# A change to a kernel

A Trainium2 kernel in raw Bass. Each change is traced through the code before it is run; then its result is given, and at the end why.

## The inputs

From the reference program:

~~~python
kernel_name = 'mk_cond_resid_d1_seqx_r2_6301cc'
_drawn_inputs = setup_inputs
def setup_inputs(seed: int=0):
    np.random.seed(seed)
    _w = jnp.asarray
    def _rec_inputs():
        import jax
        import jax.numpy as jnp
        _rk = jax.random.key(seed)
        x = -0.0002928 + 1 * jax.random.normal(jax.random.fold_in(_rk, 1), (8, 512, 512), jnp.float32)
        _lenS = 512 - jax.random.randint(jax.random.fold_in(_rk, 7), (8,), 0, max(1, 512 // 4) + 1, jnp.int32)
        _lenS2 = 512 - jax.random.randint(jax.random.fold_in(_rk, 8), (8,), 0, max(1, 512 // 4) + 1, jnp.int32)
        cond_1024 = 0.0061147 + 1.02565 * jax.random.normal(jax.random.fold_in(_rk, 11), (8, 512), jnp.float32)
        return (x, cond_1024)
    x, cond_1024 = _rec_inputs()
    def _L0_cond_setup():
        import jax, jax.numpy as jnp
        import numpy as np
        D_MODEL = 512
        NUM_HEADS = 16
        HEAD_DIM = D_MODEL // NUM_HEADS
        def _split_heads(t):
            B, S, _ = t.shape
            return t.reshape(B, S, NUM_HEADS, HEAD_DIM).transpose(0, 2, 1, 3)
        key = jax.random.key(seed)
        ks = jax.random.split(key, 8)
        B, S = (4, 512)
        scale = 1.0 / np.sqrt(D_MODEL)
        return {'x': jax.random.normal(ks[0], (B, S, D_MODEL), jnp.float32), 'tokens': jax.random.normal(ks[1], (B, 1, D_MODEL), jnp.float32), 'Wq': jax.random.normal(ks[2], (D_MODEL, D_MODEL), jnp.float32) * scale, 'bq': jnp.zeros((D_MODEL,), jnp.float32), 'Wk': jax.random.normal(ks[3], (D_MODEL, D_MODEL), jnp.float32) * scale, 'bk': jnp.zeros((D_MODEL,), jnp.float32), 'Wv': jax.random.normal(ks[4], (D_MODEL, D_MODEL), jnp.float32) * scale, 'bv': jnp.zeros((D_MODEL,), jnp.float32)}
    _L0_cond_all = _L0_cond_setup()
    _L0_cond_in = {k: v for k, v in _L0_cond_all.items() if k in ('Wq', 'bq', 'Wk', 'bk', 'Wv', 'bv')}
    del _L0_cond_all
    return {'x': x, 'cond_1024': cond_1024, 'L0_cond_Wq': _L0_cond_in['Wq'], 'L0_cond_bq': _L0_cond_in['bq'], 'L0_cond_Wk': _L0_cond_in['Wk'], 'L0_cond_bk': _L0_cond_in['bk'], 'L0_cond_Wv': _L0_cond_in['Wv'], 'L0_cond_bv': _L0_cond_in['bv']}
def setup_inputs(seed=0):
    import zlib
    import numpy as np
    out = dict(_drawn_inputs(seed))
    spreads = {'L0_cond_bq': (0.0, 0.38), 'L0_cond_bk': (0.0, 0.8), 'L0_cond_bv': (0.0, 0.1)}
    factors = {}
    for name, (base, spread) in spreads.items():
        noise = np.random.default_rng([zlib.crc32(name.encode()), seed]).standard_normal(out[name].shape)
        drawn = base * np.exp(spread * noise) if base else spread * noise
        out[name] = jnp.asarray(drawn.astype(out[name].dtype))
    for name, factor in factors.items():
        out[name] = (out[name] * factor).astype(out[name].dtype)
    return out
~~~

## The kernel

This version passes the check below. Parts that the changes do not touch are left out, as marked.

~~~python
from contextlib import ExitStack
import concourse.bass as bass
from concourse import mybir
F32 = mybir.dt.float32
F32R = mybir.dt.float32r
ALU = mybir.AluOpType
ACT = mybir.ActivationFunctionType
AXX = mybir.AxisListType.X
P = 128
B, S, D = 8, 512, 512
H, HD = 16, 32
KC = D // P
G = B * KC
NSLOT = 3
NB = 2
SLOTS = 16
SCALE = float(HD) ** -0.5
FIN = 4
NCHUNK = 6
RING_END = 25
HALF = S // 2
WARM, V_AHEAD, Q_LO_BEHIND, OPENING = 4, 8, 22, 25
FIRST_ORDER = ((0, 0, 6), (1, 0, 3), (0, 6, 12), (1, 3, 12))
FIRST_MAXIMA = (0, 1, 1, 1, 2, 1, 1, 1, 1, 1, 1, 1, 1, 1, 1, 1)
MAX_LEAD = 9
FIRST_PROJ = (1, 2, 3, 3, 3, 3, 3, 2, 2, 2, 2, 2, 2, 2, 2, 2)
PROJ = ((1, 1, 2, 2, 3, 3, 3, 3, 3, 3, 3, 2, 2, 2, 2, 1),
        (3, 3, 3, 3, 4, 4, 4, 2, 2, 2, 1, 1, 1, 1, 1, 1),
        (3, 3, 3, 3, 3, 3, 3, 3, 2, 2, 1, 1, 1, 1, 2, 2))
VALUES_AT, TOTALS_BEHIND = 1, 1
LONG_AT, LONG_BEHIND = (1, 9), (0, 3)
TURN_AT = 8
V_AT, Q_HI_AT, K_HI_AT = (6, 4, 4), (10, 7, 8), (16, 16, 16)
X_COND_AT, X_AT = 2, 4
Q_LO_AT, K_LO_AT = (11, 7, 9), (17, 17, 17)
FINISH_AT = 1
SUMS_AT = ((4, 6), (6, 8), (7, 9))
EARLY = 7
MAXIMA = ((1, 1, 1, 2, 1, 0, 2, 0, 1, 1, 1, 1, 2, 1, 0, 2),
          (1, 1, 2, 1, 1, 1, 0, 2, 0, 2, 0, 2, 1, 1, 1, 1),
          (1, 2, 2, 2, 0, 2, 0, 2, 0, 1, 1, 2, 1, 1, 1, 1),
          (1, 1, 1, 1, 2, 0, 0, 1, 0, 2, 1, 1, 0, 2, 1, 1),
          (1, 0, 1, 1, 1, 1, 1, 1, 0, 1, 1, 0, 1, 0, 0, 1),
          (1, 1, 0, 1, 1, 1, 0, 1, 1, 1, 0, 0, 0, 0, 0, 0))
LATE = (("q", 28), ("k", 28), ("q", 29), ("k", 29), ("q", 30), ("k", 30), ("q", 31), ("k", 31),
        ("v", 28), ("v", 29), ("v", 30), ("v", 31))
LATE_PROJ = ((1, 0, 3, 4, 4, 3, 3, 3, 0, 4, 1, 2, 3, 1, 2, 4),
             (0, 0, 4, 0, 4, 4, 1, 5, 1, 3, 1, 3, 2, 1, 1, 1),
             (2, 1, 5, 2, 4, 3, 2, 4, 4, 0, 3, 3, 1, 2, 1, 1),
             (1, 0, 1, 2, 4, 1, 5, 3, 1, 3, 2, 1, 2, 3, 1, 1),
             (1, 2, 1, 2, 0, 0, 0, 0, 0, 0, 0, 0, 0, 0, 0, 0))
LATE_HI = ((4, 10), (15, 22), (31, 34), (39, 43))
LATE_LO = ((5, 13), (16, 24), (32, 34), (40, 47))
LATE_V = (50, 57, 67, 69)
END_VALUES_AT = ((5, 13), (15,), (3, 7))
END_TURN_AT = 5
END_SUMS_AT = 11
POOL_ADDS = 2
END_BANKS = ((1, 7, 3), (2, 12, 4))
LAST_EARLY = (0, 1)
LAST_ORDER = (0, 2, 3)
def cond_attention(nc, xT, condT, wqT, wkT, wvT, biasT, outT):
    with ExitStack() as ctx:
        def sb(name, shape, dt=F32):
            return ctx.enter_context(nc.sbuf_tensor(name, shape, dt))
        def sem(name):
            return ctx.enter_context(nc.semaphore(name))
# ... lines 68 to 70 left out
        A = sb("A", [P, 4, S])
        room = nc.sbuf_base
        sb("weights", [P, 6, KC, D])
        after = room + 4 * 4 * KC * D
# ... lines 75 to 83 left out
        V = sb("V", [P, 2, KC, D])
        xr = sb("xr", [P, 2, S])
        hi = sb("hi", [P, 2, S], F32R)
        lo = sb("lo", [P, 2, S], F32R)
        res = sb("res", [P, 2, S])
        rr = sb("rr", [P, S])
        rc = sb("rc", [P, 2, 16])
        mf = sb("mf", [P, 2, 16])
        mx = sb("mx", [P, 2, 32], F32R)
        mt = sb("mt", [P, 2, 32])
        ones = sb("ones", [P, HD])
        cond = sb("cond", [P, KC, B])
        cT = sb("cT", [P, KC, 32])
        sel = sb("sel", [P, 32])
        part_sums = sb("part_sums", [P, 2, 4, 16])
        bqk = sb("bqk", [P, 3, KC])
        b2 = sb("b2", [P, 2, KC])
        vb = sb("vb", [P, KC, B])
        bank = [ctx.enter_context(nc.psum_tensor(f"bank{i}", [P, 512], F32)) for i in range(8)]
        MXB = bank[0:2]
        STB = bank[2:4]
        OB = bank[4:6]
        RB = bank[6:8]
        d_c = sem("d_c")
        d_b = sem("d_b")
        d_w = [[sem(f"d_w{i}{kc}") for kc in range(KC)] for i in range(3)]
        d_x0 = [sem(f"d_x0{kc}") for kc in range(KC)]
        d_x = [sem(f"d_x{i}") for i in range(2)]
        d_st = [[sem(f"d_st{i}{qk}") for qk in range(2)] for i in range(NSLOT + 1)]
        d_mr = [sem(f"d_mr{i}") for i in range(2)]
        d_ks = sem("d_ks")
        d_res = sem("d_res")
        d_res_last = sem("d_res_last")
        d_out = [sem(f"d_out{i}") for i in range(2)]
        p_sel = sem("p_sel")
        p_ks = sem("p_ks")
        p_cT = sem("p_cT")
        p_w = sem("p_w")
        p_x = sem("p_x")
        p_mh = sem("p_mh")
        p_ml = sem("p_ml")
        p_a = sem("p_a")
        a_tc = sem("a_tc")
        a_w = sem("a_w")
        a_wv = sem("a_wv")
        a_x = sem("a_x")
        a_xc = sem("a_xc")
        a_hi = sem("a_hi")
        a_v = sem("a_v")
        a_e = sem("a_e")
        v_c = sem("v_c")
        v_z = sem("v_z")
        v_b2 = sem("v_b2")
        v_vb = sem("v_vb")
        v_w = sem("v_w")
        v_x = sem("v_x")
        v_lo = sem("v_lo")
        v_mx = sem("v_mx")
        v_mt = sem("v_mt")
        v_s = sem("v_s")
        v_f = sem("v_f")
        v_a = sem("v_a")
# ... lines 146 to 156 left out
        t_pv = sem("t_pv")
        t_l = sem("t_l")
        wdram = [wqT, wkT, wvT]
        wraw = [Pt[:, 0, :, :], Pt[:, 1, :, :], V[:, 1, :, :]]
        xraw = Pt[:, 3, :, :]
        turns = {}
        AHEAD = {("q", 1): STB[0], ("k", 1): STB[1]}
        def ring_bank(use):
            return AHEAD[use] if use in AHEAD else RB[turns[use] % NB]
        def freed(use):
            kind, g = use
            return {"q": (v_lo, 2 * g + 1), "k": (v_lo, 2 * g + 2), "v": (a_v, g + 1)}[kind]
        def v_bank():
            return ring_bank(("v", G - 1))
        def other_bank():
            return ring_bank(("v", G - 2))
# ... lines 173 to 182 left out
        def st_bank(u):
            return (STB + [v_bank(), MXB[1]])[st_bank_of[u]] if u >= SLOTS * (G - 3) else STB[st_bank_of[u]]
        def o_bank(g):
            return {G - 3: other_bank(), G - 2: OB[1], G - 1: OB[0]}[g] if g >= G - 3 else OB[g % 2]
        def sums_bank(g):
            return MXB[0] if g == G - 2 else o_bank(G - 3)
        def hi_part(qk, g):
            return A[:, qk, :].bitcast(F32R) if g == 1 else hi[:, qk, :]
        def lo_part(qk, g):
            return A[:, 2 + qk, :].bitcast(F32R) if g == 1 else lo[:, qk, :]
        def parts_before(g):
            return {0: None, 1: None, 2: 0}.get(g, g - 1)
        def stack_home(g):
            if g < G - 4:
                return g % NSLOT, g // NSLOT + 1
            return (NSLOT, 1) if g == G - 4 else ((g - 4) % NSLOT, (g - 4) // NSLOT + 2)
        def stack_before(g):
            return g - NSLOT if g < G - 4 else g - 4
        def stack_landed(e, qk, g):
            home, n = stack_home(g)
            e.wait_ge(d_st[home][qk], 16 * (3 * n + (n - 1 if qk == 0 else 0)))
        def stacked(qk, g):
            home, _ = stack_home(g)
            return (Xh, Xl)[qk][:, 0, :, :] if home == NSLOT else (Qs, Ks)[qk][:, home, :, :]
        def k_by_act(qk, g):
            return qk == 1 and 3 <= g < G - 4 and (g - 2) % 3 > 0
        def maxima_at(t, n):
            return FIRST_MAXIMA[n] if t == 0 else 1 if t < G - EARLY else MAXIMA[t - (G - EARLY)][n] if t < G - 1 else 0
        def in_ring(g, kc):
            return KC * (g - 1 if g == G - 2 else g) + kc
        def exponentials(g, kc):
            return Pt2[:, kc, :, :] if g in (G - 3, G - 1) else Pt[:, in_ring(g, kc) % NCHUNK, :, :]
        def added_up(g):
            return {G - 4: V[:, 0, :, :], G - 3: A2[:, :, :], G - 1: V[:, 0, :, :]}.get(g, A[:, :, :])
        def res_rows(g):
            i = g - (G - 4)
            return (hi, lo)[i // 2][:, i % 2, :].bitcast(F32) if i >= 0 else res[:, g % 2, :]
        def out_rows(g):
            return ends[:, g - (G - 4), :] if g >= G - 4 else res[:, g % 2, :]
        def st_unit(g, kc, j):
            return SLOTS * g + 4 * kc + j + 1
        def finish_of(t):
            if t >= RING_END:
                return (t - 2,)
            return {0: (t - 2,), 1: (t - 2, t - 1), 2: ()}[t % 3] if t >= 3 else {1: (0,)}.get(t, ())
        def burst_slot(t):
            return VALUES_AT if t >= RING_END else (LONG_AT[0], LONG_AT[1], None)[t % 3]
        def sums_at(t):
            return SUMS_AT[0 if t >= RING_END else t % 3]
        def burst_of(t):
            if t >= RING_END:
                return [(t - 1, kc) for kc in range(KC)]
            first = {0: KC * t - 6, 1: KC * t - 4}[t % 3]
            return [divmod(i, KC) for i in range(first, first + NCHUNK)]
        def finished(g, i):
            return FIN * g + i
        def due(t, n, at, ahead, first=0):
            g = t - at // SLOTS + ahead
            return g if n == at % SLOTS and first <= g < G else None
        def projected(t, n, at, late_at):
            for g in (t + 3, t + 2):
                if 3 <= g < G - 4 and SLOTS * (g - 3) + at[(g - 3) % 3] == SLOTS * t + n:
                    return g
            for g, slot in enumerate(late_at, G - 4):
                if SLOTS * (G - EARLY) + slot == SLOTS * t + n:
                    return g
            return None
        def tensor_program(e):
            order = []
            def take(use):
                if use in AHEAD:
                    return ring_bank(use)
                turns[use] = len(order)
                order.append(use)
                if len(order) > NB:
                    e.wait_ge(*freed(order[-1 - NB]))
                return ring_bank(use)
            def x_wait(b, kc):
                if b == 0:
                    e.wait_ge(v_x, kc + 1)
                else:
                    e.wait_ge(p_x, KC * (b - 1) + kc + 1)
# ... lines 265 to 283 left out
            def weights_wait(qk, c, i):
                if i == 0:
                    e.wait_ge(a_w, 2 * c + qk + 1)
                elif i == 2 and c < 2:
                    e.wait_ge(v_w, 2 * c + qk + 1)
                elif i == 2:
                    e.wait_ge(p_w, KC + 2 * (c - 2) + qk + 1)
            def warm_up():
                e.wait_ge(v_c, 1)
                for i in range(WARM):
                    e.matmul(MXB[0][:, 0:256], res[:, 0, 0:P], res[:, 0, 0:256], start=True, stop=True)
            def condition():
                e.wait_ge(p_cT, 1)
                for kc in range(KC):
                    e.wait_ge(d_w[2][kc], 16)
                for kc in range(KC):
                    m = e.matmul(OB[1][32 * kc:32 * kc + 32, :], cT[:, kc, :], wraw[2][:, kc, :], start=True, stop=True)
                m.then_inc(t_tc, 1)
            def condition_sum(bk):
                e.wait_ge(p_sel, 5)
                e.wait_ge(a_tc, 1)
                for c in range(KC):
                    for j in range(4):
                        m = e.matmul(bk[32 * j:32 * j + 32, 32 + c * B:32 + (c + 1) * B],
                                     rr[:, c * P + 32 * j:c * P + 32 * j + 32], sel[:, 0:B], start=True, stop=True)
                m.then_inc(t_vb, 1)
# ... lines 310 to 324 left out
            def project(kind, g, n):
                if kind == "v":
                    project_v(g, n)
                else:
                    project_qk("qk".index(kind), g, n)
# ... lines 330 to 363 left out
            def values(g, chunks):
# ... lines 365 to 371 left out
                        e.wait_ge(v_f, finished(g - 2, FIN))
                if g == 1 and 0 in chunks:
                    e.wait_ge(v_vb, 1)
                for kc in chunks:
                    if c == 0:
                        e.wait_ge(a_v, KC * b + kc + 1)
                    e.wait_ge(a_e, st_unit(g, kc, 3))
                    for j in range(4):
                        h = 4 * c + j
                        m = e.matmul(o_bank(g)[32 * j:32 * j + 32, :], V[:, b % 2, kc, h * HD:(h + 1) * HD],
                                     exponentials(g, kc)[:, j, :], start=(kc == 0), stop=(kc == KC - 1))
                    m.then_inc(t_pv, 1)
            def totals(g, bk):
                e.wait_ge(v_s, 2 * (g + 1))
                for j in range(4):
                    m = e.matmul(bk[32 * j:32 * j + 32, 0:16], sel[:, :], part_sums[:, g % 2, j, :],
                                 start=True, stop=True)
                m.then_inc(t_l, 1)
            def end_totals(g):
                e.wait_ge(v_mx, SLOTS * G)
                e.wait_ge(v_f, finished(g - 1, 1))
                totals(g, MXB[0])
            def last_sums(g, parts):
                for kc in parts:
                    if kc == 0:
                        if g == G - 1:
                            e.wait_ge(v_f, finished(G - 3, FIN))
                            e.wait_ge(v_a, 1)
                        else:
                            e.wait_ge(v_f, finished(G - 3, 1))
                            e.wait_ge(p_a, 3 * g + POOL_ADDS)
                    else:
                        e.wait_ge(a_e, st_unit(g, kc, 3))
                    for j in range(4):
                        m = e.matmul(sums_bank(g)[32 * j:32 * j + 32, :], ones[:, :],
                                     added_up(g)[:, j, :] if kc == 0 else exponentials(g, kc)[:, j, :],
                                     start=(kc == 0), stop=(kc == KC - 1))
                if KC - 1 in parts:
                    m.then_inc(t_l, 1)
            warm_up()
            for qk, n0, n1 in FIRST_ORDER:
                for n in range(n0, n1):
                    project_qk(qk, 0, n)
            for qk in (0, 1):
                for n in range(12):
                    project_qk(qk, 1, n)
            condition()
            first = [(k, g, n) for k, g in (("v", 0), ("v", 1), ("v", 2), ("q", 2), ("k", 2)) for n in range(12)]
            for k, g, n in first[:V_AHEAD]:
                project(k, g, n)
            done = V_AHEAD
            for u in range(OPENING):
                maxima(u)
                for k, g, n in first[done:done + 2]:
                    project(k, g, n)
                done += 2
            for k, g, n in first[done:]:
                project(k, g, n)
            u, held = OPENING, None
            for t in range(G):
                i = t - (G - 3)
# ... lines 433 to 438 left out
                for n in range(SLOTS):
                    scores(t, n)
                    count = 0
                    if t < G - EARLY:
                        count = (PROJ[t % 3] if t else FIRST_PROJ)[n]
                    elif t < G - 2:
                        count = LATE_PROJ[t - (G - EARLY)][n]
# ... lines 446 to 484 left out
                    if t == G - 1 and n == END_SUMS_AT:
                        values(G - 1, LAST_EARLY)
                        last_sums(G - 2, (0,) + tuple(range(POOL_ADDS + 1, KC)))
            last_sums(G - 1, LAST_ORDER)
            values(G - 1, tuple(range(len(LAST_EARLY), KC)))
        def scalar_program(e):
            def w_hi(qk, c):
                e.wait_ge(d_w[qk][c], 16)
                e.activation(Wh[:, qk, c, :], wraw[qk][:, c, :], ACT.Copy).then_inc(a_w, 1)
            def wv_hi(kc):
                e.wait_ge(d_w[2][kc], 16)
                e.activation(Wvh[:, kc, :], wraw[2][:, kc, :], ACT.Copy).then_inc(a_wv, 1)
            def x0_hi(kc):
                e.wait_ge(d_x0[kc], 16)
                e.activation(Xh[:, 0, kc, :], xraw[:, kc, :], ACT.Identity, bias=cond[:, kc, 0:1]).then_inc(a_x, 1)
            def x_cond(b, kc):
                n = KC * (b - 1) + kc
                x = xr[:, n % 2, :]
                e.wait_ge(d_x[n % 2], 16 * (n // 2 + 1))
                e.activation(x, x, ACT.Identity, bias=cond[:, kc, b:b + 1]).then_inc(a_xc, 1)
            def x_hi(b, kc):
                n = KC * (b - 1) + kc
                e.wait_ge(a_xc, n + 1)
                if b >= 2 and kc == 0:
                    e.wait_ge(t_pj, 2 * KC * (b - 1))
                    e.wait_ge(t_vj, KC * (b - 1))
                e.activation(Xh[:, b % 2, kc, :], xr[:, n % 2, :], ACT.Copy).then_inc(a_x, 1)
            def copy_part():
                e.wait_ge(t_tc, 1)
                e.activation(rr[:, :], OB[1][:, :], ACT.Copy).then_inc(a_tc, 1)
            def qk_hi(qk, g):
                b, c = divmod(g, KC)
                e.wait_ge(t_pj, 2 * g + qk + 1)
                if qk == 0 and g == 0:
                    e.wait_ge(v_b2, 1)
                if (before := parts_before(g)) is not None:
                    stack_landed(e, qk, before)
                e.activation(hi_part(qk, g), ring_bank(("qk"[qk], g))[:, :], ACT.Identity,
                             bias=b2[:, qk, c:c + 1]).then_inc(a_hi, 1)
            def stack_k_hi(g):
                sl, _ = stack_home(g)
                e.wait_ge(t_st, SLOTS * (stack_before(g) + 1))
                e.wait_ge(a_hi, 2 * g + 2)
                for r in (0, 2):
                    e.dma_start(stacked(1, g)[r:96:3, :, :].bitcast(F32),
                                hi_part(1, g).bitcast(F32)).then_inc(d_st[sl][1], 16)
            def v_copy(g):
                b, c = divmod(g, KC)
                e.wait_ge(t_vj, g + 1)
                if b >= 2 and c == 0:
                    e.wait_ge(t_pv, KC * KC * (b - 1))
                e.activation(V[:, b % 2, c, :], ring_bank(("v", g))[:, :], ACT.Copy).then_inc(a_v, 1)
            def exps(g, n):
                kc, j = divmod(n, 4)
                u = SLOTS * g + n
                if n == 0 and g == G - 3:
                    e.wait_ge(t_pj, 2 * G)
                elif j == 0 and g == G - 1:
                    e.wait_ge(t_pv, KC * (G - 3) + kc + 1)
                    e.wait_ge(p_a, 3 * (G - 3) + max(kc, 1))
                elif j == 0 and g != G - 3 and in_ring(g, kc) >= NCHUNK:
                    before, k = divmod(in_ring(g, kc) - NCHUNK, KC)
                    e.wait_ge(t_pv, KC * before + k + 1)
                    e.wait_ge(p_a, 3 * before + max(k, 1))
                if g == 0 and j == 3 and kc < 2:
                    e.wait_ge(p_w, KC + 3 + kc)
                e.wait_ge(t_st, u + 1)
                e.activation(exponentials(g, kc)[:, j, :], st_bank(u)[:, :], ACT.Exp, scale=SCALE).then_inc(a_e, 1)
            e.dma_start(cond[:, :, :], condT).then_inc(d_c, 16)
            e.wait_ge(v_c, 1)
            e.activation(rc[:, 0, :], res[:, 0, 0:16], ACT.Copy)
            e.wait_ge(d_c, 16)
            x0_hi(0)
            w_hi(0, 0)
            x0_hi(1)
            w_hi(1, 0)
            x0_hi(2)
            x0_hi(3)
            w_hi(0, 1)
            qk_hi(0, 0)
            w_hi(1, 1)
            wv_hi(0)
            qk_hi(1, 0)
            for kc in range(1, KC):
                wv_hi(kc)
            qk_hi(0, 1)
            qk_hi(1, 1)
            copy_part()
            w_hi(0, 2)
            w_hi(1, 2)
            v_copy(0)
            for kc in (0, 1):
                x_cond(1, kc)
                x_hi(1, kc)
# ... lines 579 to 590 left out
            for t in range(G):
                for n in range(SLOTS):
                    exps(t, n)
                    if (g := projected(t, n, V_AT, LATE_V)) is not None:
                        v_copy(g)
                    if (g := due(t, n, X_COND_AT, 3, 3)) is not None and g + KC < G:
                        x_cond(g // KC + 1, g % KC)
                    if (g := due(t, n, X_AT, 3, 3)) is not None and g + KC < G:
                        x_hi(g // KC + 1, g % KC)
                    if (g := projected(t, n, Q_HI_AT, [at[0] for at in LATE_HI])) is not None:
                        qk_hi(0, g)
                    if (g := projected(t, n, K_HI_AT, [at[1] for at in LATE_HI])) is not None:
                        qk_hi(1, g)
                        if k_by_act(1, g):
                            stack_k_hi(g)
            g = G - 1
            b, c = divmod(g, KC)
            half = res_rows(g)[:, 0:HALF]
            e.wait_ge(d_res_last, 64)
            e.activation(half, half, ACT.Identity, bias=vb[:, c, b:b + 1]).then_inc(a_rb, 1)
            e.wait_ge(p_h, 1)
            e.dma_start(outT[b, c * P:(c + 1) * P, 0:HALF], out_rows(g)[:, 0:HALF]).then_inc(d_out[g % 2], 16)
        def vector_program(e):
            def w_lo(qk, c):
                e.wait_ge(a_w, 2 * c + qk + 1)
                e.tensor_tensor(Wl[:, qk, c, :], wraw[qk][:, c, :], Wh[:, qk, c, :].bitcast(F32),
                                ALU.subtract).then_inc(v_w, 1)
            def x0_lo(kc):
                e.wait_ge(a_x, kc + 1)
                e.scalar_tensor_tensor(Xl[:, 0, kc, :], xraw[:, kc, :], cond[:, kc, 0:1], Xh[:, 0, kc, :].bitcast(F32),
                                       ALU.add, ALU.subtract).then_inc(v_x, 1)
            def no_maxima(sl):
                e.memset(Qs[96:128, sl, :, :].bitcast(F32), 0.0).then_inc(v_z, 1)
            def value_bias(bk):
                e.wait_ge(t_vb, 1)
                e.tensor_tensor(vb[:, :, :], bqk[:, 2, :].unsqueeze(2).to_broadcast([P, KC, B]),
                                bk[:, 32:32 + KC * B].rearrange("p (c b) -> p c b", b=B), ALU.subtract).then_inc(v_vb, 1)
            def qk_lo(qk, g):
                b, c = divmod(g, KC)
                if qk == 0 and g == 0:
                    e.wait_ge(v_b2, 1)
                e.wait_ge(a_hi, 2 * g + qk + 1)
                if (before := parts_before(g)) is not None:
                    stack_landed(e, qk, before)
                e.scalar_tensor_tensor(lo_part(qk, g), ring_bank(("qk"[qk], g))[:, :], b2[:, qk, c:c + 1],
                                       hi_part(qk, g).bitcast(F32), ALU.add, ALU.subtract).then_inc(v_lo, 1)
            def row_maxima(u):
                g, m = divmod(u, SLOTS)
                qc, j = divmod(m, 4)
                if m == 0 and g >= 2:
                    e.wait_ge(p_ml, g - 1)
                if m == 0 and g == G - 1:
                    e.wait_ge(a_v, G - 1)
                to = other_bank() if g == G - 1 else mf[:, g % 2, :]
                e.wait_ge(t_mx, u + 1)
                e.reduce_max(to[:, 4 * j + qc:4 * j + qc + 1], MXB[u % 2][:, :], AXX).then_inc(v_mx, 1)
            def last_parts():
                e.wait_ge(v_mx, SLOTS * G)
                e.wait_ge(v_mt, G - 2)
                m, g = other_bank()[:, 0:16], G - 1
                e.tensor_copy(mx[:, g % 2, 0:16], m).then_inc(v_mh, 1)
                e.wait_ge(v_mh, 1)
                e.tensor_tensor(mx[:, g % 2, 16:32], m, mx[:, g % 2, 0:16].bitcast(F32),
                                ALU.subtract).then_inc(v_ml, 1)
            def maxima_turned(g):
                if g < G - 1:
                    e.wait_ge(p_ml, g + 1)
                else:
                    e.wait_ge(v_ml, 1)
                if g >= 2:
                    e.wait_ge(d_mr[g % 2], 64 * (g // 2))
                e.transpose(mt[:, g % 2, :], mx[:, g % 2, :].bitcast(F32)).then_inc(v_mt, 1)
            def key_sums(g, i):
                if i == 0:
                    e.wait_ge(p_a, 3 * (g + 1))
                    if g >= 2:
                        e.wait_ge(t_l, g - 1)
                e.tensor_reduce(part_sums[:, g % 2, 2 * i:2 * i + 2, :].rearrange("p j n -> p (j n)"),
                                added_up(g)[:, 2 * i:2 * i + 2, :].rearrange("p j (n i) -> p (j n) i", i=32), AXX, ALU.add,
                                apply_transpose=True).then_inc(v_s, 1)
            def sums_inverted(g, bk):
                e.wait_ge(t_l, g + 1)
                if finished(g, 1) > 1:
                    e.wait_ge(v_f, finished(g, 1) - 1)
                e.reciprocal(rc[:, g % 2, :], bk[:, 0:16]).then_inc(v_f, 1)
            def last_sums_inverted(g):
                e.wait_ge(t_l, g + 1)
                e.wait_ge(v_f, finished(g - 1, FIN))
                e.transpose(rr[:, :], sums_bank(g)[:, :]).then_inc(v_s, 1)
                e.wait_ge(v_s, g + G - 1)
                e.reciprocal(rc[:, g % 2, :], rr[:, :].rearrange("p (n i) -> p n i", i=32)[:, :, 0]).then_inc(v_f, 1)
            def add_first():
                e.wait_ge(v_s, 2 * (G - 3))
                e.wait_ge(a_e, st_unit(G - 1, 1, 3))
                e.tensor_tensor(added_up(G - 1), Pt2[:, 0, :, :], Pt2[:, 1, :, :], ALU.add).then_inc(v_a, 1)
            def inverse_turned(g):
                e.wait_ge(v_f, finished(g, 2) - 1)
                e.transpose(rr[:, :].rearrange("p (n i) -> p n i", i=32),
                            rc[:, g % 2, :].unsqueeze(2).to_broadcast([P, 16, 32])).then_inc(v_f, 1)
            def normalised(g):
                O = o_bank(g)
                e.wait_ge(v_f, finished(g, 3) - 1)
                e.wait_ge(t_pv, KC * (g + 1))
                e.tensor_tensor(O[:, :], O[:, :], rr[:, :], ALU.mult).then_inc(v_f, 1)
            def added(g):
                O = o_bank(g)
                b, c = divmod(g, KC)
                e.wait_ge(v_f, finished(g, 4) - 1)
                if g == 0:
                    e.wait_ge(v_vb, 1)
                if g < G - 4:
                    e.wait_ge(d_res, 16 * (g + 1))
                else:
                    e.wait_ge(d_res_last, 64)
                e.scalar_tensor_tensor(out_rows(g), O[:, :], vb[:, c, b:b + 1], res_rows(g),
                                       ALU.add, ALU.add).then_inc(v_f, 1)
            def last_finished():
                g = G - 1
                O, out = o_bank(g), out_rows(g)
                b, c = divmod(g, KC)
                e.wait_ge(v_f, finished(g, 2))
                e.wait_ge(t_pv, KC * (g + 1))
                e.tensor_tensor(out[:, 0:HALF], O[:, 0:HALF], rr[:, 0:HALF], ALU.mult).then_inc(v_h, 1)
                e.tensor_tensor(O[:, HALF:S], O[:, HALF:S], rr[:, HALF:S], ALU.mult).then_inc(v_f, 1)
                e.wait_ge(v_f, finished(g, 3))
                e.wait_ge(d_res_last, 64)
                e.scalar_tensor_tensor(out[:, HALF:S], O[:, HALF:S], vb[:, c, b:b + 1], res_rows(g)[:, HALF:S],
                                       ALU.add, ALU.add).then_inc(v_f, 1)
            e.memset(res[:, 0, 0:256], 0.0).then_inc(v_c, 1)
            e.memset(cT[:, :, :], 0.0).then_inc(v_c, 1)
            e.memset(ones[:, :], 1.0).then_inc(v_c, 1)
            no_maxima(0)
            e.wait_ge(d_c, 16)
            x0_lo(0)
            w_lo(0, 0)
            x0_lo(1)
            w_lo(1, 0)
            x0_lo(2)
            x0_lo(3)
            e.wait_ge(d_b, 16)
            e.tensor_tensor(b2[:, :, :], bqk[:, 0:2, :], bqk[:, 0:2, :], ALU.add).then_inc(v_b2, 1)
            w_lo(0, 1)
            qk_lo(0, 0)
# ... lines 734 to 747 left out
            for t in range(G - 1):
                for n in range(SLOTS):
# ... lines 750 to 752 left out
                    if t < G - 2 and len(finish_of(t)) != 2 and (g := due(t, n, TURN_AT if t < G - 3 else END_TURN_AT, 1, 1)) is not None:
                        maxima_turned(g)
                    if (g := projected(t, n, Q_LO_AT, [at[0] for at in LATE_LO])) is not None:
                        qk_lo(0, g)
                    if (t, n) == (1, burst_slot(1)):
                        value_bias(OB[1])
                    if t < G - 3 and n == burst_slot(t):
                        for g in finish_of(t):
# ... lines 761 to 764 left out
                            if g + 2 == t and len(finish_of(t)) == 2:
                                maxima_turned(t + 1)
                    if (g := projected(t, n, K_LO_AT, [at[1] for at in LATE_LO])) is not None:
                        qk_lo(1, g)
                    if t < G - 3 and (g := due(t, n, sums_at(t)[0], -1)) is not None:
# ... lines 770 to 772 left out
            def finish(g):
                sums_inverted(g, MXB[0])
                inverse_turned(g)
                normalised(g)
                added(g)
# ... lines 778 to 794 left out
        def pool_program(e):
            def w_lo(c):
                for qk in (0, 1):
                    e.wait_ge(a_w, 2 * c + qk + 1)
                    e.tensor_tensor(Wl[:, qk, c, :], wraw[qk][:, c, :], Wh[:, qk, c, :].bitcast(F32),
                                    ALU.subtract).then_inc(p_w, 1)
            def x_lo(b, kc):
                n = KC * (b - 1) + kc
                e.wait_ge(a_x, KC + n + 1)
                e.tensor_tensor(Xl[:, b % 2, kc, :], xr[:, n % 2, :], Xh[:, b % 2, kc, :].bitcast(F32),
                                ALU.subtract).then_inc(p_x, 1)
            def parts(g):
                e.wait_ge(v_mx, SLOTS * (g + 1))
                if g >= 2:
                    e.wait_ge(v_mt, g - 1)
                e.tensor_copy(mx[:, g % 2, 0:16], mf[:, g % 2, :]).then_inc(p_mh, 1)
                e.wait_ge(p_mh, g + 1)
                e.tensor_tensor(mx[:, g % 2, 16:32], mf[:, g % 2, :], mx[:, g % 2, 0:16].bitcast(F32),
                                ALU.subtract).then_inc(p_ml, 1)
            def add(g, kc):
                if kc == 1 and g == 0:
                    for qk in (0, 1):
                        e.wait_ge(d_st[1][qk], 16 * 3)
                if kc == 1 and g == G - 4:
                    e.wait_ge(t_pv, KC * (G - KC))
                elif kc == 1 and g == G - 3:
                    e.wait_ge(t_vj, G)
                elif kc == 1 and g == G - 2:
                    e.wait_ge(v_s, 2 * (G - 4))
                elif kc == 1 and g >= 1:
                    e.wait_ge(v_s, 2 * g)
                if kc > 1:
                    e.wait_ge(p_a, 3 * g + kc - 1)
                e.wait_ge(a_e, st_unit(g, kc, 3))
                sums = added_up(g)
                e.tensor_tensor(sums, exponentials(g, 0) if kc == 1 else sums, exponentials(g, kc), ALU.add).then_inc(p_a, 1)
            e.memset(sel[:, :], 0.0).then_inc(p_sel, 1)
            for j in range(4):
                e.wait_ge(p_sel, j + 1)
                e.affine_select(out=sel[:, :], in_=sel[:, :], compare_op=ALU.not_equal, fill=1.0, base=-32 * j,
                                pattern=[[-1, 32]], channel_multiplier=1).then_inc(p_sel, 1)
            e.wait_ge(p_sel, 5)
            for sl in range(NSLOT):
                e.memset(Ks[96:128, sl, :, :].bitcast(F32), -1.0).then_inc(p_ks, 1)
            e.wait_ge(p_ks, NSLOT)
            e.wait_ge(d_c, 16)
            e.wait_ge(v_c, 2)
            e.tensor_copy(cT[:, :, 0:B], cond[:, :, :]).then_inc(p_cT, 1)
            for kc in range(KC):
                e.wait_ge(a_wv, kc + 1)
                e.tensor_tensor(Wvl[:, kc, :], wraw[2][:, kc, :], Wvh[:, kc, :].bitcast(F32),
                                ALU.subtract).then_inc(p_w, 1)
            w_lo(2)
            x_lo(1, 0)
            x_lo(1, 1)
            parts(0)
            w_lo(3)
            x_lo(1, 2)
            for t in range(G - 3):
                if t >= 1:
                    add(t - 1, 3)
                b, kc = divmod(t + 3, KC)
                if b + 1 < B:
                    x_lo(b + 1, kc)
                parts(t + 1)
                add(t, 1)
                add(t, 2)
            parts(G - 2)
            add(G - 4, 3)
            add(G - 3, 1)
            add(G - 3, 2)
            add(G - 3, 3)
            for kc in range(1, POOL_ADDS + 1):
                add(G - 2, kc)
            half = out_rows(G - 1)[:, 0:HALF]
            e.wait_ge(a_rb, 1)
            e.wait_ge(v_h, 1)
            e.tensor_tensor(half, half, res_rows(G - 1)[:, 0:HALF], ALU.add).then_inc(p_h, 1)
        def sync_program(e):
            def w(i, n):
                e.dma_start(wraw[i][:, n, :], wdram[i][n]).then_inc(d_w[i][n], 16)
            def load_x0(kc):
                e.dma_start(xraw[:, kc, :], xT[0, kc * P:(kc + 1) * P, :]).then_inc(d_x0[kc], 16)
            def stack(qk, g):
                sl, _ = stack_home(g)
                dst = stacked(qk, g)
                if g >= NSLOT and g != G - 4 and qk == 0:
                    e.wait_ge(t_st, SLOTS * (stack_before(g) + 1))
                if g >= NSLOT and g != G - 4 and qk == 0:
                    e.dma_start(dst[96:98, :, :].bitcast(F32),
                                dst[98:100, :, :].bitcast(F32)).then_inc(d_st[sl][qk], 16)
                for r in ((0, 1), (0, 2))[qk] if not k_by_act(qk, g) else ():
                    e.wait_ge(a_hi, 2 * g + qk + 1)
                    e.dma_start(dst[r:96:3, :, :].bitcast(F32),
                                hi_part(qk, g).bitcast(F32)).then_inc(d_st[sl][qk], 16)
                e.wait_ge(v_lo, 2 * g + qk + 1)
                r = (2, 1)[qk]
                e.dma_start(dst[r:96:3, :, :].bitcast(F32),
                            lo_part(qk, g).bitcast(F32)).then_inc(d_st[sl][qk], 16)
            def maxima_rows(g):
                if g >= NSLOT and g != G - 4:
                    e.wait_ge(t_st, SLOTS * (stack_before(g) + 1))
                e.wait_ge(v_mt, g + 1)
                rows = stacked(0, g)[96:98, :, :].rearrange("h j (q a i) -> h (j q) a i", a=4, i=32)
                for a in range(4 if g > 0 else 2):
                    e.dma_start(rows[:, :, a, :].bitcast(F32),
                                mt[32 * a:32 * a + 32, g % 2, :]).then_inc(d_mr[g % 2], 16)
            def load_x(b, kc):
                n = KC * (b - 1) + kc
                if n >= 2:
                    e.wait_ge(p_x, n - 1)
                e.dma_start(xr[:, n % 2, :], xT[b, kc * P:(kc + 1) * P, :]).then_inc(d_x[n % 2], 16)
            def load_res(g):
                b, c = divmod(g, KC)
                if g >= G - 4:
                    for qk in (0, 1):
                        stack_landed(e, qk, G - 1)
                elif g >= 2:
                    e.wait_ge(d_out[g % 2], 16 * (g // 2))
                e.dma_start(res_rows(g), xT[b, c * P:(c + 1) * P, :]).then_inc(d_res if g < G - 4 else d_res_last, 16)
            def store(g):
                b, c = divmod(g, KC)
                e.wait_ge(v_f, finished(g, FIN))
                e.dma_start(outT[b, c * P:(c + 1) * P, :], out_rows(g)).then_inc(d_out[g % 2], 16)
            def rows_loaded(t):
                if t > RING_END:
                    return (t - 2,)
                return {0: (), 1: (t - 1,), 2: (t - 1, t)}[t % 3] if t < RING_END - 1 else ()
            load_x0(0)
            w(0, 0)
            load_x0(1)
            w(1, 0)
            load_x0(2)
            load_x0(3)
            e.dma_start(bqk[:, :, :], biasT).then_inc(d_b, 16)
            w(0, 1)
            w(1, 1)
            for n in range(KC):
                w(2, n)
            stack(0, 0)
            stack(1, 0)
            w(0, 2)
            w(1, 2)
            load_x(1, 0)
            load_x(1, 1)
            stack(0, 1)
            stack(1, 1)
            w(0, 3)
            w(1, 3)
            load_x(1, 2)
            load_x(1, 3)
            maxima_rows(0)
            stack(0, 2)
            stack(1, 2)
            for t in range(G - 3):
                b, kc = divmod(t + 3, KC)
                if b + 1 < B and t >= 1:
                    load_x(b + 1, kc)
                for g in rows_loaded(t):
                    load_res(g)
                if 1 <= t <= G - EARLY:
                    stack(0, t + 2)
                    stack(1, t + 2)
                if len(finish_of(t)) == 1 and t >= 3:
                    store(t - 2)
                if t == G - EARLY:
                    e.wait_ge(t_pj, 2 * (G - KC))
                    e.wait_ge(t_vj, G - KC)
                    e.dma_start(Xl[96:128, 0, :, :].bitcast(F32), Ks[96:128, 0, :, :].bitcast(F32)).then_inc(d_ks, 16)
                    e.dma_start(Xh[98:128, 0, :, :].bitcast(F32), Qs[98:128, 0, :, :].bitcast(F32)).then_inc(d_ks, 16)
                    e.dma_start(Xh[96:98, 0, :, :].bitcast(F32), Qs[98:100, 0, :, :].bitcast(F32)).then_inc(d_ks, 16)
                if t >= G - EARLY:
                    stack(0, t + 3)
                    if t > G - EARLY:
                        stack(1, t + 3)
                maxima_rows(t + 1)
                if t == G - EARLY:
                    stack(1, t + 3)
                if t < 3 or len(finish_of(t)) == 2:
                    for g in finish_of(t):
                        store(g)
            load_res(G - 5)
            maxima_rows(G - 2)
            for g in range(G - 4, G):
                load_res(g)
            maxima_rows(G - 1)
            for g in range(G - 5, G - 1):
                store(g)
            g = G - 1
            b, c = divmod(g, KC)
            e.wait_ge(v_f, finished(g, FIN))
            e.dma_start(outT[b, c * P:(c + 1) * P, HALF:S], out_rows(g)[:, HALF:S]).then_inc(d_out[g % 2], 16)
            for i in range(2):
                e.wait_ge(d_out[i], 16 * (G // 2 + i))
        block = ctx.enter_context(nc.Block())
        @block.tensor
        def _(e):
            tensor_program(e)
        @block.scalar
        def _(e):
            scalar_program(e)
        @block.vector
        def _(e):
            vector_program(e)
        @block.gpsimd
        def _(e):
            pool_program(e)
        @block.sync
        def _(e):
            sync_program(e)
def kernel(x, cond_1024, L0_cond_Wq, L0_cond_bq, L0_cond_Wk, L0_cond_bk, L0_cond_Wv, L0_cond_bv):
    import numpy as np
    import concourse.bacc as bacc
    from concourse.bass_utils import run_bass_kernel_spmd
    def rows(a):
        return np.ascontiguousarray(np.asarray(a))
    def heads_inner(a):
        a = np.asarray(a)
        return a.reshape(KC, 4, HD, -1).transpose(0, 2, 1, 3).reshape(a.shape)
    def chunks(a):
        return a.reshape(KC, P, KC, P).transpose(2, 1, 0, 3).reshape(KC, P, D)
    biases = [heads_inner(L0_cond_bq), heads_inner(L0_cond_bk), np.asarray(L0_cond_bv)]
    arrays = {
        "xT": rows(np.asarray(x).transpose(0, 2, 1)),
        "condT": rows(np.asarray(cond_1024).T.reshape(KC, P, B).transpose(1, 0, 2)),
        "wqT": rows(chunks(heads_inner(L0_cond_Wq).T)),
# ... lines 1021 to 1025 left out
    args = [nc.dram_tensor(n, a.shape, mybir.dt.from_np(a.dtype), kind="ExternalInput").ap()
            for n, a in arrays.items()]
    out = nc.dram_tensor("outT", (B, D, S), F32, kind="ExternalOutput").ap()
# ... lines 1029 to 1032 left out
~~~

## The check

Each version is built for the chip and then run in the instruction-level simulator with its race detector on. The run must end, and the outputs must be finite and agree with the reference within bounds. A version can fail by a data race, a semaphore race, a deadlock, NaN or inf, wrong values, a read of memory that it has not written, or a refusal by the build. The simulator fills memory that was never written with NaN and refuses most reads of bytes that still belong to an earlier tile. The race detector takes semaphore waits and drains, with what follows from them, as order. Queue order serves between TensorE's matmuls and transposes, except in the row-tile case below; on another engine it does not order a compute instruction's write after an earlier compute instruction's read, whatever the distance. It also counts as data races, when nothing orders them, two engines on one PSUM bank and 32-partition quadrant, reads included; two matmuls from different row tiles of one tiling mode into one bank and quadrant; and two Pool instructions in which different Q7 cores both read or both write the same 16 partitions, the cores being counted from each operand's start partition. A wait on an engine's compute instruction covers its earlier compute instructions. Most reads of SBUF or PSUM bytes last written under another tensor's name are refused, padding included.

## Change 1, to the kernel above

~~~diff
--- before.py
+++ after.py
@@ -24,17 +24,15 @@
 FIRST_MAXIMA = (0, 1, 1, 1, 2, 1, 1, 1, 1, 1, 1, 1, 1, 1, 1, 1)
 MAX_LEAD = 9
 FIRST_PROJ = (1, 2, 3, 3, 3, 3, 3, 2, 2, 2, 2, 2, 2, 2, 2, 2)
-PROJ = ((1, 1, 2, 2, 3, 3, 3, 3, 3, 3, 3, 2, 2, 2, 2, 1),
-        (3, 3, 3, 3, 4, 4, 4, 2, 2, 2, 1, 1, 1, 1, 1, 1),
-        (3, 3, 3, 3, 3, 3, 3, 3, 2, 2, 1, 1, 1, 1, 2, 2))
+PROJ = ((1, 1, 2, 2, 3, 3, 3, 3, 3, 3, 3, 2, 2, 2, 2, 1), (3, 3, 3, 3, 3, 3, 3, 3, 1, 1, 2, 2, 2, 1, 2, 1), (3, 3, 3, 3, 3, 3, 3, 2, 2, 2, 2, 2, 1, 2, 1, 1))
 VALUES_AT, TOTALS_BEHIND = 1, 1
 LONG_AT, LONG_BEHIND = (1, 9), (0, 3)
 TURN_AT = 8
-V_AT, Q_HI_AT, K_HI_AT = (6, 4, 4), (10, 7, 8), (16, 16, 16)
+V_AT, Q_HI_AT, K_HI_AT = (6, 4, 4), (10, 7, 10), (16, 16, 16)
 X_COND_AT, X_AT = 2, 4
-Q_LO_AT, K_LO_AT = (11, 7, 9), (17, 17, 17)
+Q_LO_AT, K_LO_AT = (11, 10, 11), (17, 17, 17)
 FINISH_AT = 1
-SUMS_AT = ((4, 6), (6, 8), (7, 9))
+SUMS_AT = ((4, 6), (3, 5), (3, 6))
 EARLY = 7
 MAXIMA = ((1, 1, 1, 2, 1, 0, 2, 0, 1, 1, 1, 1, 2, 1, 0, 2),
           (1, 1, 2, 1, 1, 1, 0, 2, 0, 2, 0, 2, 1, 1, 1, 1),
@@ -112,7 +110,7 @@
         d_st = [[sem(f"d_st{i}{qk}") for qk in range(2)] for i in range(NSLOT + 1)]
         d_mr = [sem(f"d_mr{i}") for i in range(2)]
         d_ks = sem("d_ks")
-        d_res = sem("d_res")
+        d_res = [sem(f"d_res{i}") for i in range(2)]
         d_res_last = sem("d_res_last")
         d_out = [sem(f"d_out{i}") for i in range(2)]
         p_sel = sem("p_sel")
@@ -219,6 +217,8 @@
             return (hi, lo)[i // 2][:, i % 2, :].bitcast(F32) if i >= 0 else res[:, g % 2, :]
         def out_rows(g):
             return ends[:, g - (G - 4), :] if g >= G - 4 else res[:, g % 2, :]
+        def additions(g, kc):
+            return 4 * g + (1, 1, 2, 4)[kc]
         def st_unit(g, kc, j):
             return SLOTS * g + 4 * kc + j + 1
         def finish_of(t):
@@ -399,7 +399,7 @@
                             e.wait_ge(v_a, 1)
                         else:
                             e.wait_ge(v_f, finished(G - 3, 1))
-                            e.wait_ge(p_a, 3 * g + POOL_ADDS)
+                            e.wait_ge(p_a, additions(g, POOL_ADDS))
                     else:
                         e.wait_ge(a_e, st_unit(g, kc, 3))
                     for j in range(4):
@@ -541,11 +541,11 @@
                     e.wait_ge(t_pj, 2 * G)
                 elif j == 0 and g == G - 1:
                     e.wait_ge(t_pv, KC * (G - 3) + kc + 1)
-                    e.wait_ge(p_a, 3 * (G - 3) + max(kc, 1))
+                    e.wait_ge(p_a, additions(G - 3, kc))
                 elif j == 0 and g != G - 3 and in_ring(g, kc) >= NCHUNK:
                     before, k = divmod(in_ring(g, kc) - NCHUNK, KC)
                     e.wait_ge(t_pv, KC * before + k + 1)
-                    e.wait_ge(p_a, 3 * before + max(k, 1))
+                    e.wait_ge(p_a, additions(before, k))
                 if g == 0 and j == 3 and kc < 2:
                     e.wait_ge(p_w, KC + 3 + kc)
                 e.wait_ge(t_st, u + 1)
@@ -661,10 +661,9 @@
                     e.wait_ge(d_mr[g % 2], 64 * (g // 2))
                 e.transpose(mt[:, g % 2, :], mx[:, g % 2, :].bitcast(F32)).then_inc(v_mt, 1)
             def key_sums(g, i):
-                if i == 0:
-                    e.wait_ge(p_a, 3 * (g + 1))
-                    if g >= 2:
-                        e.wait_ge(t_l, g - 1)
+                e.wait_ge(p_a, additions(g, 3) - 1 + i)
+                if i == 0 and g >= 2:
+                    e.wait_ge(t_l, g - 1)
                 e.tensor_reduce(part_sums[:, g % 2, 2 * i:2 * i + 2, :].rearrange("p j n -> p (j n)"),
                                 added_up(g)[:, 2 * i:2 * i + 2, :].rearrange("p j (n i) -> p (j n) i", i=32), AXX, ALU.add,
                                 apply_transpose=True).then_inc(v_s, 1)
@@ -699,7 +698,7 @@
                 if g == 0:
                     e.wait_ge(v_vb, 1)
                 if g < G - 4:
-                    e.wait_ge(d_res, 16 * (g + 1))
+                    e.wait_ge(d_res[g % 2], 16 * (g // 2 + 1))
                 else:
                     e.wait_ge(d_res_last, 64)
                 e.scalar_tensor_tensor(out_rows(g), O[:, :], vb[:, c, b:b + 1], res_rows(g),
@@ -824,10 +823,15 @@
                 elif kc == 1 and g >= 1:
                     e.wait_ge(v_s, 2 * g)
                 if kc > 1:
-                    e.wait_ge(p_a, 3 * g + kc - 1)
+                    e.wait_ge(p_a, additions(g, kc - 1))
                 e.wait_ge(a_e, st_unit(g, kc, 3))
                 sums = added_up(g)
-                e.tensor_tensor(sums, exponentials(g, 0) if kc == 1 else sums, exponentials(g, kc), ALU.add).then_inc(p_a, 1)
+                if kc < 3:
+                    e.tensor_tensor(sums, exponentials(g, 0) if kc == 1 else sums, exponentials(g, kc), ALU.add).then_inc(p_a, 1)
+                else:
+                    for j in (0, 2):
+                        half = sums[:, j:j + 2, :]
+                        e.tensor_tensor(half, half, exponentials(g, 3)[:, j:j + 2, :], ALU.add).then_inc(p_a, 1)
             e.memset(sel[:, :], 0.0).then_inc(p_sel, 1)
             for j in range(4):
                 e.wait_ge(p_sel, j + 1)
@@ -911,15 +915,13 @@
                         stack_landed(e, qk, G - 1)
                 elif g >= 2:
                     e.wait_ge(d_out[g % 2], 16 * (g // 2))
-                e.dma_start(res_rows(g), xT[b, c * P:(c + 1) * P, :]).then_inc(d_res if g < G - 4 else d_res_last, 16)
+                e.dma_start(res_rows(g), xT[b, c * P:(c + 1) * P, :]).then_inc(d_res[g % 2] if g < G - 4 else d_res_last, 16)
             def store(g):
                 b, c = divmod(g, KC)
                 e.wait_ge(v_f, finished(g, FIN))
                 e.dma_start(outT[b, c * P:(c + 1) * P, :], out_rows(g)).then_inc(d_out[g % 2], 16)
             def rows_loaded(t):
-                if t > RING_END:
-                    return (t - 2,)
-                return {0: (), 1: (t - 1,), 2: (t - 1, t)}[t % 3] if t < RING_END - 1 else ()
+                return ((t,), (), (t - 1, t))[t % 3] if t < RING_END - 1 else ()
             load_x0(0)
             w(0, 0)
             load_x0(1)
@@ -950,8 +952,8 @@
                 b, kc = divmod(t + 3, KC)
                 if b + 1 < B and t >= 1:
                     load_x(b + 1, kc)
-                for g in rows_loaded(t):
-                    load_res(g)
+                if t > RING_END:
+                    load_res(t - 2)
                 if 1 <= t <= G - EARLY:
                     stack(0, t + 2)
                     stack(1, t + 2)
@@ -973,6 +975,8 @@
                 if t < 3 or len(finish_of(t)) == 2:
                     for g in finish_of(t):
                         store(g)
+                for g in rows_loaded(t):
+                    load_res(g)
             load_res(G - 5)
             maxima_rows(G - 2)
             for g in range(G - 4, G):
~~~

### Trace

1. Hunks in order.
 - `PROJ` rows 1 and 2 get new spacing.
 - `Q_HI_AT[2]` goes from 8 to 10, and `Q_LO_AT` from (11, 7, 9) to (11, 10, 11). `SUMS_AT` rows 1 and 2 become (3, 5) and (3, 6).
 - `d_res` becomes two semaphores, by parity of g.
 - `additions(g, kc)` is new: 4g + (1, 1, 2, 4)[kc].
 - `last_sums`, two branches of `exps`, `key_sums` and `add` count `p_a` with it.
 - `added` waits `d_res[g % 2]` for 16 * (g // 2 + 1).
 - `add` at kc = 3 becomes two Pool instructions on halves of `sums`.
 - `load_res` increments by parity. `rows_loaded` changes, and its loads move to the end of the sync iteration. The loads for t > 25 stay where they were.

2. Projection counts. New row 1: 8 threes are 24, then 1+1+2+2+2+1+2+1 = 12, total 36. New row 2: 7 threes are 21, five twos 10, then 1+2+1+1 = 5, total 36. The old rows also gave 36, so three uses of 12 per step are still completed. Row 1 reaches 12 at slot 3 and 24 at slot 7; row 2 reaches 12 at slot 3 and 24 at slot 8.

3. Can ACT wait for a projection that PE issues only after something ACT has yet to do? The order of kinds inside a step sits in left-out lines; v, q, k fits the constants.
 - Row 1: `v_copy` after exps slot 4 (v complete at slot 3). `qk_hi(0)` after exps slot 7; q completes after `scores(t, 7)`, which needs only earlier exponentials to free its bank.
 - Row 2: `qk_hi(0)` at slot 10, q complete at slot 8.
 - The k use starts at slot 8 and needs, by `take`, the v use two back: `a_v`, given by ACT at slot 4.
 - K stays at 16, that is slot 0 of the next step.

 None of these closes a cycle.

4. Does the later `qk_lo(0, g)` hold PE? `freed` for q is `v_lo` 2g+1, wanted by the v use at slot 0 of step t+1. Vector gives it at slot 10 or 11 of step t. For t % 3 == 1 it now comes after the burst at slot 9, whose finishes wait `t_l` and `t_pv`. PE produces those within step t. The only ring wait left in that step is k's on `a_v`; the next wait on this `v_lo` is in step t+1. So vector can leave slot 9 without PE having `v_lo` 2g+1. Order stays q(g), k(g): `qk_lo(1, g-1)` is at slot 1, before slot 10, so the numbering holds.
 The buffer `hi[:, 0, :]` is rewritten for g+1 only after `stack_landed(e, qk, before)`, whose lo DMA waited `v_lo`. That covers vector's later read.

5. The `p_a` counts. Per group: kc = 1 one, kc = 2 one, kc = 3 two. Groups 0 to G-3 each receive all four: the loop does `add(t - 1, 3)` to G-5, then the tail adds G-4 and G-3. Group 0: values 1, 2, 3, 4; `additions(0, ·)` is 1, 1, 2, 4. Group 15: 61 to 64. Group G-2 = 30: base 120, and two adds give 122 = `additions(30, 2)`.
 `exps` for G-1 waits 117, 117, 118, 120; the last covers both halves reading `Pt2[:, 3]`. Ring reuse with k = 3 waits 4 * before + 4, again both halves. No printed wait keeps the 3g form.

6. Halves against `key_sums`. For g = 0, i = 0 it waits 3, the first half, and reads `added_up(g)[:, 0:2]`; i = 1 waits 4 and reads `[:, 2:4]`. Could the second half meet count 3 first? Each Q7 core takes instructions in queue order, and an instruction completes only when all eight cores are done, as the Trainium skill states for the GPSIMD engine. Instruction N therefore ends no later than N+1. While vector reads j 0 and 1, Pool writes j 2 and 3: disjoint bytes. The two adds start on partition 0 with 128 partitions, so the core assignment agrees, and both read sums already covered by `e.wait_ge(p_a, additions(g, kc - 1))`, 4g+2. Operands are fp32 SBUF slices, legal for Pool.

7. Next writer of `A`: `add(g + 1, 1)` waits `v_s` 2(g+1), both reductions, and the second reduction waited for the second half. Groups G-4, G-3 and G-2 keep their special waits; G-2 waits `v_s` 2(G-4), the reductions through G-5 that read `A`. That orders the reuse.

8. Earlier sums at slot 3. `key_sums(t-1, 0)` needs `add(t-1, 3)`, the first Pool act of iteration t. Pool's iteration t-1 needs `parts(t)`, whose maxima vector reads in step t-1 (25 units lead before step 0), then `v_s` 2(t-1) from step t-1, and exponentials of t-1. Nothing there waits for vector past slot 3 of step t.
 The `t_l` wait concerns totals of t-3. For t = 4 that is group 1, finished at t = 3. For t = 5, group 2, finished at t = 4. For t = 6, group 3, also t = 4. So `part_sums` is free and vector does not block itself. Steps from 25 on use row 0, unchanged.

9. Row loads. t = 0 loads 0; t = 2 loads 1 and 2; t = 3 loads 3; t = 5 loads 4 and 5; t = 21 loads 21; t = 23 loads 22 and 23; t = 24 none. Then t = 26, 27, 28 load 24, 25, 26, and 27 follows as G-5. Every row once.
 Consumers: group 0 finishes at t = 1, 1 at t = 3, 2 and 3 at t = 4, 22 at t = 24, 23 at t = 25. Each of these loads stands in an earlier sync iteration.

10. Can sync block? `load_res(2)` waits `d_out[0]` 16: `store(0)` issued at t = 1. `load_res(3)` waits `d_out[1]` 16: `store(1)` in the same iteration t = 3, issued above it. `load_res(4)`, `load_res(5)` wait 32: stores 2 and 3 at t = 4. `load_res(6)` waits 48: `store(4)` at t = 6. Before each load stands `maxima_rows(t + 1)`, given by vector at slot 8 when t % 3 is 0 or 2, ahead of the finish in the following step. No cycle appears.

11. `load_res(0)` now writes `res[:, 0, :]` at the end of iteration 0, nearer to the warm-up. Readers are the four warm-up matmuls and ACT's copy into `rc`; the writer is vector's memset. Sync has passed `e.wait_ge(v_mt, 2)` in `maxima_rows(1)`, which follows `t_mx` from PE maxima after the warm-up and vector's memset; sync also waited `a_hi`, covering ACT's earlier copy. All ordered.

12. `d_res[g % 2]`: can two loads on one semaphore be in flight? The load of g+2 waits for `store(g)`, which waits for `added(g)`, which waited for load g. One in flight per semaphore, as the DMA page of the Trainium skill advises. Values: g = 5 gives 48, the third odd load; g = 27 gives 224, the fourteenth. No semaphore race arises.

13. Forecast: no fault found on the printed lines. The riskiest new access is vector's first-half reduction beside Pool's second-half add, closed by `e.wait_ge(p_a, additions(g, 3) - 1 + i)` and disjoint j. What remains uncertain is PE's left-out burst code beside the moved slots. The version is expected to pass.

Verdict before the run: it passes the check (chance of passing: 88 in 100).

### Result

The version passed the check. It also gave the right result on a Trainium2 chip.

## Why change 1 passed

A near version failed with a semaphore race:

~~~text
SemaphoreRace: DVE (I-6515) waits for semaphore $131 d_res >= 32, which can be met by SP (I-8755) (incremented it to 32) and also by SP (I-8757) (incremented it to 48): on hardware the wait may pass after either.
~~~

From that version to this one (the hunks that bear on the fault; 6 others are left out):

~~~diff
--- before.py
+++ after.py
@@ -113,5 +111,5 @@
         d_mr = [sem(f"d_mr{i}") for i in range(2)]
         d_ks = sem("d_ks")
-        d_res = sem("d_res")
+        d_res = [sem(f"d_res{i}") for i in range(2)]
         d_res_last = sem("d_res_last")
         d_out = [sem(f"d_out{i}") for i in range(2)]
@@ -700,5 +699,5 @@
                     e.wait_ge(v_vb, 1)
                 if g < G - 4:
-                    e.wait_ge(d_res, 16 * (g + 1))
+                    e.wait_ge(d_res[g % 2], 16 * (g // 2 + 1))
                 else:
                     e.wait_ge(d_res_last, 64)
@@ -912,5 +916,5 @@
                 elif g >= 2:
                     e.wait_ge(d_out[g % 2], 16 * (g // 2))
-                e.dma_start(res_rows(g), xT[b, c * P:(c + 1) * P, :]).then_inc(d_res if g < G - 4 else d_res_last, 16)
+                e.dma_start(res_rows(g), xT[b, c * P:(c + 1) * P, :]).then_inc(d_res[g % 2] if g < G - 4 else d_res_last, 16)
             def store(g):
                 b, c = divmod(g, KC)
~~~

The easiest place to break is the row loads. At t = 2 `rows_loaded` gives (1, 2), so `load_res(1)` and `load_res(2)` are issued together. The second waits only `d_out[0]`, which says nothing of the first.

With one `d_res`, `added(1)` waited for 32. The message says load I-8755 to 32 or I-8757 to 48 can meet it; these are likely rows 1 and 2. The DMA page names the hazard: two DMAs in flight on one semaphore can fill each other's count.

This version keeps it right with `d_res[g % 2]` and `16 * (g // 2 + 1)`. Neighbours in a pair differ in parity. Row g + 2 waits for `store(g)`, which follows `added(g)` and so load g, leaving one load in flight per semaphore.

The first kernel also loaded 1 and 2 together on one `d_res`, but before `maxima_rows(3)`. Likely a PE wait on later SP DMAs, passed on to vector, covered both loads; `maxima` and `scores` are left out. The new place, after `maxima_rows(t + 1)`, loses that cover. The skill page says completion is not FIFO per issuing engine.

The trace in hindsight. The forecast was right. Step 12 decided it: load g + 2 waits for `store(g)`, which follows `added(g)`, so one load is in flight per semaphore; row 5 recounts to 48 and row 27 to 224. The trace did not say what the split prevents: loads 1 and 2, issued together at t = 2, would meet one count. Steps 3, 4 and 13 rested on left-out projection and burst code, and step 3 guessed the order v, q, k. The pass settles that doubt in the simulator, and the one chip run gave the right result.

To carry over. When DMA loads are moved later on their queue, check for each shared completion semaphore whether two loads can be in flight at the wait, and whether a later transfer's wait used to cover them.
